# A change to a kernel

A Trainium2 kernel in raw Bass. Each change is traced through the code before it is run; then its result is given, and at the end why.

## The kernel

This version passes the check below. Parts that the changes do not touch are left out, as marked.

~~~python
from contextlib import ExitStack
import numpy as np
import concourse.bass as bass
from concourse import mybir
F32 = mybir.dt.float32
F32R = mybir.dt.float32r
BF16 = mybir.dt.bfloat16
U8 = mybir.dt.uint8
ALU = mybir.AluOpType
ACT = mybir.ActivationFunctionType
AX = mybir.AxisListType
P = 128
B, S, D = 2, 1024, 256
N = B * S
NT = N // P
BT = S // P
DC = D // P
# ... lines 18 to 21 left out
F = 64
EC = 8
# ... lines 24 to 26 left out
MAGIC = 12582912.0
# ... lines 28 to 30 left out
WIDE = 2
# ... lines 32 to 40 left out
        self.eng, self.sem, self.met = eng, signal, {}
    def wait_ge(self, name, value):
        if value > self.met.get(name, 0):
            self.met[name] = value
            self.eng.wait_ge(self.sem(name), value)
class Order:
    def __init__(self):
        self.steps, self.number, self.count = [], {}, {}
    def add(self, *steps):
        for step in steps:
            kind = step[0]
            self.count[kind] = self.count.get(kind, 0) + 1
            self.number[step] = self.count[kind]
            self.steps.append(step)
    def at(self, *step):
        return self.number[step]
    def meet(self):
        self.add(("meet", self.count.get("meet", 0)))
def together(*chains):
    chains = [iter(c) for c in chains]
    while chains:
        for c in list(chains):
            step = next(c, None)
            if step is None:
                chains.remove(c)
            else:
                yield step
def weave(first, second, lead=0, spare=0, heavy=1, cost=1.0):
# ... lines 69 to 90 left out
def norm_chain(L, T):
    if L:
        yield ("r", L, T)
    yield ("stats", L, T)
    yield ("aggr", L, T)
    yield ("unit", L, T)
    if L not in (3, 7):
        yield ("turn", L, T)
        yield ("put", L, T)
    if L == 7:
        yield ("store", T)
def norm_vector(e, w, k):
    sem, at = k.sem, k.order.at
    def src(L, T):
        return k.xt(T) if L == 0 else k.r4[:, lane_of(L, T), :]
    def stats(L, T):
# ... lines 107 to 109 left out
    def aggr(L, T):
        w.wait_ge("ln.stats", at("stats", L, T))
        e.bn_aggr(k.mv[:, lane_of(L, T), :], k.st6[:, lane_of(L, T), :]).then_inc(sem("ln.aggr"), 1)
    def unit(L, T):
        lane = lane_of(L, T)
# ... lines 115 to 122 left out
def norm_pool(e, w, k):
    sem, at = k.sem, k.order.at
    def aggr(L, T):
# ... lines 126 to 131 left out
def norm_tensor(e, w, k):
    sem, at = k.sem, k.order.at
    def turn(L, T):
        lane = lane_of(L, T)
        w.wait_ge("ln.unit", at("unit", L, T))
        bank, name, value = turn_room(k, L, T)
        half = net_half(L, T)
        w.wait_ge(name, value)
        src = k.xs4[:, lane, :] if L in (0, 1) else k.xt(T)
# ... lines 141 to 144 left out
def norm_scalar(e, w, k):
    sem, at = k.sem, k.order.at
    def put(L, T):
        bank, half = turn_room(k, L, T)[0], net_half(L, T)
        w.wait_ge("ln.turn", at("turn", L, BT + T % BT if L in (1, 2) else T))
        if L in (0, 1):
            g = 4 * L
            for c in range(DC):
                m = e.activation(k.XT[:, c, T * P:(T + 1) * P], k.PS[:, bank, half + c * P:half + (c + 1) * P], ACT.Identity,
                                 scale=k.lnc[:, g + c:g + c + 1], bias=k.lnc[:, g + 2 + c:g + 3 + c])
# ... lines 155 to 158 left out
def flips_tensor(e, w, k):
    sem = k.sem
    def flip(n):
        kind, srcs, dst, bank, by = k.flips[n]
# ... lines 163 to 169 left out
        if kind in ("x0", "x0q", "x0k"):
# ... lines 171 to 182 left out
        if kind in ("gate", "up", "down"):
# ... lines 184 to 192 left out
def flip_space(k, n):
    kind, srcs, dst, bank, by = k.flips[n]
    return k.PS[:, bank, :] if srcs[0].dtype == F32 else k.PS[:, bank, :].bitcast(BF16), srcs[0].shape[0], srcs[0].shape[1]
def flip_source(k, n):
    kind, srcs, dst, bank, by = k.flips[n]
    ps, rows_, width = flip_space(k, n)
    src = ps[0:width, 0:len(srcs) * rows_]
    return dst, src.rearrange("p (h v) -> p h v", v=16) if kind in ("x0q", "x0k") else src
def flips_scalar(e, w, k):
    sem, at = k.sem, k.order.at
    def flip(n):
        if k.flips[n][4] != "scalar":
            return
        dst, src = flip_source(k, n)
# ... lines 207 to 212 left out
def flips_vector(e, w, k):
    sem, at = k.sem, k.order.at
    def flip(n):
        if k.flips[n][4] != "vector":
            return
        dst, src = flip_source(k, n)
# ... lines 219 to 245 left out
    k.wr = [sb("t1", [P, EC * D], scope=sc), sb("t2", [P, DC * EC * P], scope=sc)]
# ... lines 247 to 260 left out
def opening_sync(e, w, k):
    sem, a = k.sem, k.a
    def open_():
        e.dma_start(k.X[:, :].rearrange("p (t d) -> p t d", d=D), a["x"].rearrange("b (t p) d -> p (b t) d", p=P)).then_inc(sem("load.x"), 16)
# ... lines 265 to 272 left out
        e.dma_start(k.wr[0][:, :].rearrange("p (c d) -> p c d", c=EC), a["L0_ffn_w1"].rearrange("(c p) d -> p c d", p=P)).then_inc(sem("load.ternary"), 16)
        e.dma_start(k.wr[1][:, :].rearrange("p (c d) -> p c d", c=DC), a["L0_ffn_w2"].rearrange("(c p) d -> p c d", p=P)).then_inc(sem("load.ternary"), 16)
        w.wait_ge("load.x", 16)
    return {"open": open_}
def opening_scalar(e, w, k):
    sem, a = k.sem, k.a
    def open_():
# ... lines 280 to 288 left out
        w.wait_ge("zero", 1)
# ... lines 290 to 304 left out
def opening_vector(e, w, k):
    sem = k.sem
    def open_():
        w.wait_ge("ident", 1)
        e.tensor_copy(k.identb[:, :], k.ident[:, :]).then_inc(sem("identb"), 1)
# ... lines 310 to 317 left out
        e.reciprocal(par[:, 6:7], par[:, 5:6]).then_inc(sem("par.dve"), 1)
# ... lines 319 to 326 left out
        w.wait_ge("zero", 2)
# ... lines 328 to 333 left out
        y.then_inc(sem("x0.ones"), 1)
# ... lines 335 to 341 left out
    def coefficients():
        first = k.sq[:, :, 0, :].rearrange("p s (t j) -> p s t j", j=6)
        second = k.sq[:, :, 1, :].rearrange("p s (t j) -> p s t j", j=6)
        w.wait_ge("rec.zero", 1)
        for dst, col in ((first[:, :, :, 0], 8), (first[:, :, :, 3], 8), (second[:, :, :, 0], 12), (second[:, :, :, 3], 7)):
            e.tensor_scalar(dst, dst, k.par[:, col:col + 1], None, ALU.add)
    return {"open": open_, "spectrum": spectrum, "coefficients": coefficients}
def opening_pool(e, w, k):
    sem = k.sem
    def open_():
        e.memset(k.x0col[:, :], 0.0).then_inc(sem("zero"), 1)
        e.memset(k.ident[:, :], 0.0).then_inc(sem("zeroed"), 1)
        w.wait_ge("zeroed", 1)
        e.affine_select(out=k.ident[:, :], in_=k.ident[:, :], compare_op=ALU.not_equal, fill=1.0,
                        base=0, pattern=[[-1, P]], channel_multiplier=1).then_inc(sem("ident"), 1)
        e.memset(k.ones[:, :], 1.0)
        e.memset(k.neghalf[:, :], -0.5)
        e.memset(k.sq[:, :, :, :], 0.0).then_inc(sem("rec.zero"), 1)
# ... lines 360 to 366 left out
        y.then_inc(sem("zero"), 1)
    return {"open": open_}
def opening_tensor(e, w, k):
    sem = k.sem
    def spectrum(n):
        for b in range(B):
            for part in range(2):
                for c in range(DC):
                    m = e.matmul(k.PS[b * F:(b + 1) * F, 2 * part + n, :], k.wtT[:, c, part * F:(part + 1) * F],
                                 k.XT[:, c, b * S + n * 512:b * S + (n + 1) * 512], start=c == 0, stop=c == DC - 1)
        m.then_inc(sem("spectrum"), 1)
    return {"spectrum": spectrum}
def recurrence_order(k):
    o = k.order
    for d in range(DC):
        for h in range(2):
            k.flip_of("ffn", [k.w1[:, c, d * P:(d + 1) * P] for c in range(4 * h, 4 * h + 4)], k.W1T[:, d, h * 512:(h + 1) * 512], 3 + h, "scalar")
    for n, j in enumerate(range(0, 8, 2)):
        k.flip_of("ffn", [k.w2[:, c, q * P:(q + 1) * P] for q in (j, j + 1) for c in range(2)],
                  k.W2T[:, j:j + 2, :].rearrange("p q d -> p (q d)"), 1 + n % 2, "scalar")
    first = list(range(2, len(k.flips)))
    for b in range(B):
        k.flip_of("context", [k.cm[:, b, c * P:(c + 1) * P] for c in range(DC)], k.ctxT[:, :, b * S2:b * S2 + P], 6 + b, "scalar")
    second = list(range(first[-1] + 1, len(k.flips)))
    for nm in k.x0raw:
        for d in range(DC):
            src = [k.x0raw[nm][:, c, d * P:(d + 1) * P] for c in range(DC)]
            if nm in k.x0P:
                k.flip_of({"Wq": "x0q", "Wk": "x0k"}[nm], src, k.x0P[nm][:, d, :].rearrange("p (h v) -> p h v", v=32)[:, :, 1:17], 5 + d, "scalar")
            else:
                k.flip_of("x0", src, k.x0T[nm][:, d, :], 5 + d, "scalar")
    k.x0flipped = sum(by == "scalar" for *_, by in k.flips)
# ... lines 399 to 405 stand in the diff
                  k.w2i[:, j:j + 2, :].rearrange("p q d -> p (q d)"), 6 + n % 2, "scalar")
    third = list(range(second[-1] + 1, len(k.flips)))
    o.add(*[("flip", n) for n in first])
    o.add(("absolute",))
    o.add(*[("flip", n) for n in second])
    o.add(("tails",))
    o.add(("rec_in", 0), ("rec_in", 1))
    o.add(*[("rec", j) for j in range(30)])
    o.add(("tern_scale",))
    o.add(("rec", 30))
    o.add(("tern_inverse",))
# ... lines 417 to 426 left out
    o.meet()
    k.near_tiles = [b * BT + t for t in range(BT) for b in range(B)]
    needs = {}
    for n, T in enumerate(k.near_tiles):
        needs["n.query", T] = [("put", 2, T)] + ([("r", 3, k.near_tiles[n - 2])] if n > 1 else [])
# ... lines 432 to 456 left out
        self.o, self.needs, self.steps = o, needs, iter(steps)
        self.take()
    def take(self):
        self.left, self.step = next(self.steps, (0, None))
    def offer(self, passed):
        while self.step and all(s in self.o.number for s in self.needs.get(self.step, ())):
# ... lines 463 to 470 left out
def network_chain(t):
    pair = [b * BT + t for b in range(B)]
    def norm(L, gap):
        for kind, wait in (("r", gap), ("stats", 0), ("aggr", 0), ("unit", 5), ("turn", 0), ("put", 0)):
            for i, T in enumerate(pair):
                yield 0 if i else wait, (kind, L, T)
# ... lines 477 to 484 left out
def recurrence_vector(e, w, k):
    sem, at = k.sem, k.order.at
    def tern_scale():
        w.wait_ge("aside", 1)
        e.tensor_scalar(k.wsc[:, 2:4], k.PS[:, 0, 0:2], 1.0 / (D * EC * P), 1e-5, ALU.mult, ALU.max).then_inc(sem("tern.factor"), 1)
    def tern_inverse():
        w.wait_ge("tern.factor", 1)
        e.reciprocal(k.wsc[:, 4:6], k.wsc[:, 2:4]).then_inc(sem("tern.factor"), 1)
    def rec(t):
# ... lines 494 to 504 left out
        e.tensor_scalar(o, bass.AP(k.nx, 2, [[6, P], [0, 2], [3, 2]]), 10.0, -10.0, ALU.min, ALU.max).then_inc(sem("rec.clip"), 1)
# ... lines 506 to 510 left out
    def r(L, T):
        b, t = T // BT, T % BT
        if L == 1:
            w.wait_ge("net.from", at("from", 1, t))
        else:
            w.wait_ge("net.down", at("down", 1, t))
            w.wait_ge("net.bias", at("down", b, t))
        e.scalar_tensor_tensor(k.r4[:, b, :], k.PS[:, 0, b * D:(b + 1) * D], 0.1, k.xt(T), ALU.mult, ALU.add).then_inc(sem("ln.r"), 1)
    return {"tern_scale": tern_scale, "tern_inverse": tern_inverse, "rec": rec, "carry": carry, "r12": r}
def recurrence_tensor(e, w, k):
    sem, at = k.sem, k.order.at
    def absolute():
        w.wait_ge("tern.scalar", 2)
        e.matmul(k.PS[:, 0, 0:2], k.ones[:, :], k.wsc[:, 0:2], start=True, stop=True).then_inc(sem("aside"), 1)
# ... lines 525 to 530 left out
    def from_(b, t):
        w.wait_ge("rec.out", t + 1)
        if t:
            w.wait_ge("ln.put", at("put", 2, BT + t - 1))
        e.matmul(k.PS[:, 0, b * D:(b + 1) * D], k.zs[:, b, :], k.wfT[:, :], start=True, stop=True).then_inc(sem("net.from"), 1)
    def up(t, j):
        for b in range(B):
            w.wait_ge("ln.put", at("put", 1, b * BT + t))
# ... lines 539 to 549 left out
def recurrence_scalar(e, w, k):
    sem, at = k.sem, k.order.at
# ... lines 552 to 576 left out
    def rec_out(c):
# ... lines 578 to 580 left out
        for b in range(B):
            for part in range(2):
                src = k.sq[b * F:(b + 1) * F, c % 2, 1, :].rearrange("p (t j) -> p t j", j=6)
# ... lines 584 to 587 left out
    sem, at = k.sem, k.order.at
# ... lines 589 to 643 left out
def near_tensor(e, w, k):
    sem, at, PS = k.sem, k.order.at, k.PS
# ... lines 646 to 698 left out
    def mix(T):
        n, b = at("n.query", T), T // BT
        w.wait_ge("n.exp", 5 * n)
        w.wait_ge("value.done", B)
        w.wait_ge("x0.ones", 1)
# ... lines 704 to 710 left out
    def spread(T):
        n = at("n.query", T)
        w.wait_ge("n.yS", n)
        for m in range(4):
            y = e.transpose(PS[:, 2 + n % 2, m * P:(m + 1) * P], k.nyS[:, m, :], k.ident[:, :])
        y.then_inc(sem("n.spread"), 1)
# ... lines 717 to 729 left out
def near_scalar(e, w, k):
    sem, at, PS = k.sem, k.order.at, k.PS
    def key(m):
        w.wait_ge("n.key", m + 1)
        w.wait_ge("x0.ones", 1)
        e.activation(k.nkT[:, m, :, 0:S2], PS[:, m, 0:B * S2].rearrange("p (b s) -> p b s", b=B), ACT.Identity, bias=k.x0col[:, 4 + m:5 + m]).then_inc(sem("n.k"), 1)
# ... lines 736 to 757 left out
    def mix(T):
        n = at("n.query", T)
        w.wait_ge("n.mix", n)
        w.wait_ge("n.spread", n - 1)
        e.copy(k.nyS[:, :, :].rearrange("p m q -> p (m q)"), PS[:, 2 + n % 2, :]).then_inc(sem("n.yS"), 1)
    def back(T):
# ... lines 764 to 766 left out
        e.copy(k.nyT[:, :, :].rearrange("p c q -> p (c q)"), PS[:, 2 + n % 2, 0:D]).then_inc(sem("n.yT"), 1)
    return {"n.key": key, "n.query": query, "n.peak": peak, "n.turned": turned, "n.mix": mix, "n.back": back}
def near_vector(e, w, k):
    sem, at, PS = k.sem, k.order.at, k.PS
    def value(b):
        w.wait_ge("n.value", b + 1)
        w.wait_ge("zero", 2)
# ... lines 774 to 779 left out
    def top(T, part):
        n = at("n.query", T)
        w.wait_ge("n.peak", n - 1)
        w.wait_ge("n.score", 2 * n - 1 + part)
        for j in range(4):
            if part:
                dst, src = k.nnm[:, 3, j, 0:1], PS[:, 4 + j, 0:S2]
            else:
                dst, src = k.nnm[:, 0:3, j, 0], PS[:, 4 + j, 0:3 * S2].rearrange("p (m s) -> p m s", m=3)
            e.tensor_reduce(dst, src, AX.X, ALU.max, negate=True).then_inc(sem("n.max"), 1)
    def normal(T):
        n = at("n.query", T)
        own = PS[:, 2 + n % 2, :].rearrange("p (h v) -> p h v", v=32)
        w.wait_ge("n.spread", n)
        w.wait_ge("n.back", n - 1)
        e.reciprocal(k.nrl[:, :], own[:, :, 16]).then_inc(sem("n.rl"), 1)
        w.wait_ge("n.rl", n)
        e.tensor_tensor(k.ny[:, :].rearrange("p (h v) -> p h v", v=16), own[:, :, 0:16], bass.AP(k.nrl, 0, [[H, P], [1, H], [0, 16]]), ALU.mult).then_inc(sem("n.y"), 1)
    def r(L, T):
        n = at("n.query", T)
        w.wait_ge("n.out", n)
        w.wait_ge("n.offset", n)
        e.tensor_tensor(k.r4[:, lane_of(3, T), :], PS[:, 2 + n % 2, D:2 * D], k.xt(T), ALU.add).then_inc(sem("ln.r"), 1)
    return {"n.value": value, "n.top": top, "n.normal": normal, "r3": r}
def near_pool(e, w, k):
    sem, at = k.sem, k.order.at
    def out(T):
        w.wait_ge("ln.put", at("put", 2, T))
        e.tensor_tensor(k.xt(T), k.xt(T), k.x0bo[:, :], ALU.add).then_inc(sem("n.offset"), 1)
    return {"n.out": out}
# ... lines 810 to 999 stand in the diff
        k.WzT = sb("WzT", [P, HP, D], scope=sc)
        k.wqkv = [sb(f"w{n}T", [P, DC, H * 64], scope=inner) for n in "qkv"]
        k.raw = [sb(f"w{n}raw", [64, D * H], scope=lo) for n in "qkv"]
        k.wz = sb("wz", [P, DC, 64 * H], scope=lo)
        k.wzp = sb("wzp", [P, DC, 64 * H], scope=lo)
    k.qT = [sb(f"qT{s}", [P, S], scope=inner) for s in range(2)]
    k.kT = [sb(f"kT{s}", [P, S], scope=inner) for s in range(2)]
    k.V = [sb(f"V{s}", [P, BT, P], scope=inner) for s in range(2)]
    k.px = [sb(f"px{s}", [P, 2, S], scope=inner) for s in range(2)]
    k.pT = [sb(f"pT{s}", [P, 2 * BT, P], scope=inner) for s in range(2)]
# ... lines 1010 to 1013 left out
def causal_order(k):
# ... lines 1015 to 1017 left out
    for m in range(3):
        v = k.raw[m][:, :].rearrange("q (d h) -> q h d", h=H)
        for c in range(DC):
            for hf in range(2):
                k.flip_of("qkv", [v[:, hf * 8 + q, c * P:(c + 1) * P] for q in range(8)], k.wqkv[m][:, c, hf * 512:(hf + 1) * 512], n % 4, ("vector", "scalar")[n % 2])
# ... lines 1023 to 1032 left out
    def tail(b):
        groups = []
        for T in range(b * BT, (b + 1) * BT):
# ... lines 1036 to 1040 left out
    for group in prepare(0):
# ... lines 1042 to 1062 left out
    for step in o.steps:
        ends = []
        if step[0] in ("cq", "ck", "cv"):
# ... lines 1066 to 1083 left out
def causal_groups(qt):
    blocks = [(h, j) for h in (1, 0) for j in range(qt + 1)]
    return [blocks[i:i + 4] for i in range(0, len(blocks), 4)]
def causal_tensor(e, w, k):
    sem, at, PS = k.sem, k.order.at, k.PS
    def cq(u, blk):
        b, pair = u // HP, u % HP
        bank, name, value = k.room["cq", u, blk]
# ... lines 1092 to 1097 left out
        bank, name, value = k.room["ck", u, blk]
# ... lines 1099 to 1102 left out
    def cv(u, hf):
        b, pair = u // HP, u % HP
        bank, name, value = k.room["cv", u, hf]
# ... lines 1106 to 1133 left out
        for i, group in enumerate(causal_groups(qt)):
# ... lines 1135 to 1155 left out
        t, ln = T % BT, T % LANES
        w.wait_ge("c.y", 2 * (T // BT + 1) * HP)
        bank = ln
# ... lines 1159 to 1167 left out
def causal_scalar(e, w, k):
    sem, at, PS = k.sem, k.order.at, k.PS
# ... lines 1170 to 1172 left out
    def cs(u, qt):
        n = at("cs", u, qt) - 1
        width = (qt + 1) * P
        for h in range(2):
            bank = causal_bank(qt, h)
            src = PS[:, bank:bank + 2, :].rearrange("p b q -> p (b q)")[:, 0:width] if width > 512 else PS[:, bank, 0:width]
# ... lines 1179 to 1185 left out
        for i, group in enumerate(causal_groups(qt)):
# ... lines 1187 to 1195 left out
def causal_vector(e, w, k):
    sem, at, PS = k.sem, k.order.at, k.PS
# ... lines 1198 to 1204 left out
    def cv(u, hf):
        w.wait_ge("c.vmm", at("cv", u, hf))
        e.tensor_copy(k.V[u % 2][:, hf * 4:hf * 4 + 4, :].rearrange("p j v -> p (j v)"), PS[:, k.room["cv", u, hf][0], :]).then_inc(sem("c.v"), 1)
    def cs(u, qt):
        n = at("cs", u, qt) - 1
        width = (qt + 1) * P
        for h in range(2):
            bank = causal_bank(qt, h)
            src = PS[:, bank:bank + 2, :].rearrange("p b q -> p (b q)")[:, 0:width] if width > 512 else PS[:, bank, 0:width]
# ... lines 1214 to 1218 left out
        for i, group in enumerate(causal_groups(qt)):
# ... lines 1220 to 1233 left out
        ln = T % LANES
# ... lines 1235 to 1238 left out
    sem, at = k.sem, k.order.at
# ... lines 1240 to 1250 left out
    sem, a = k.sem, k.a
# ... lines 1252 to 1265 left out
    k.xqT = sb("xqT", [P, HP, P], scope=sc)
# ... lines 1267 to 1312 left out
    T = NT - 1
# ... lines 1314 to 1317 left out
    for step in k.order.steps:
# ... lines 1319 to 1329 left out
def cross_tensor(e, w, k):
    sem, at, PS = k.sem, k.order.at, k.PS
# ... lines 1332 to 1337 left out
    def value(b, p0):
        n = at("x.value", b, p0)
        w.wait_ge("value.done", B + n - 2)
# ... lines 1341 to 1350 left out
    def query(g, hf):
        if g == 0:
            w.wait_ge("value.done", 3 * B)
        bank, name, value = k.xroom["x.query", g, hf]
        w.wait_ge(name, value)
        project("q", g, hf, bank).then_inc(sem("x.query"), 1)
# ... lines 1357 to 1366 left out
    def turn(g, n):
        bank, name, value = k.xroom["x.turn", g, n]
        w.wait_ge("x.normal", at("x.normal", g, n // 2 if n < 4 else 1))
        w.wait_ge(name, value)
        for q in range(4):
            src = k.xPm[:, 4 * n + q, :] if n < 4 else k.xPt[:, 4 * q:4 * q + 4, :].rearrange("p h j -> p (h j)")
            y = e.transpose(PS[:, bank, q * P:(q + 1) * P], src, k.ident[:, :])
        y.then_inc(sem("x.turn"), 1)
    def gate(g, hf):
        bank, name, value = k.xroom["x.gate", g, hf]
        w.wait_ge(name, value)
        project("g", g, hf, bank).then_inc(sem("x.gate"), 1)
    def mix(g, hf):
        b = g // BT
        bank, name, value = k.xroom["x.mix", g, hf]
# ... lines 1382 to 1391 left out
    def out(g):
        w.wait_ge("x.y", at("x.mix", g, 1))
        if g:
            w.wait_ge("ln.r", at("r", 6, g - 1))
            w.wait_ge("ln.put", at("put", 6, g - 1))
# ... lines 1397 to 1400 left out
def cross_scalar(e, w, k):
    sem, at, PS = k.sem, k.order.at, k.PS
# ... lines 1403 to 1405 left out
    def key(m):
        w.wait_ge("x.key", m + 1)
        e.copy(k.xkT[:, m, :], PS[:, m % 4, 0:B * S2]).then_inc(sem("x.kT"), 1)
    def query(g, hf):
        w.wait_ge("x.query", at("x.query", g, hf))
        e.mul(k.xqT[:, 4 * hf:4 * hf + 4, :].rearrange("p m q -> p (m q)"), PS[:, k.xroom["x.query", g, hf][0], :], 0.125).then_inc(sem("x.qT"), 1)
    def score(g, n):
        if g:
            w.wait_ge("x.normal", at("x.normal", g - 1, n > 0))
        for p in range(2):
            w.wait_ge("x.max", score_count(k, g, n, p))
            for h in score_heads(n, p):
                y = e.activation(k.xS[:, h, :], k.xS[:, h, :], ACT.Exp, scale=-1.0, bias=k.xnm[:, h:h + 1], accum_out=k.xsm[:, h:h + 1])
            y.then_inc(sem("x.exp"), 1)
    def turn(g, n):
        if n % 2:
            w.wait_ge("x.turn", at("x.turn", g, n))
            e.copy(k.xPT[:, 4 * n:4 * n + 4, :].rearrange("p n q -> p (n q)"), PS[:, k.xroom["x.turn", g, n][0], :]).then_inc(sem("x.pT.scalar"), 1)
    def gate(g, hf):
        bank = k.xroom["x.gate", g, hf][0]
        w.wait_ge("x.gate", at("x.gate", g, hf))
        if g:
            w.wait_ge("x.y", at("x.mix", g - 1, hf))
        for q in range(4):
            m = 4 * hf + q
            y = e.activation(k.xgT[:, m, :], PS[:, bank, q * P:(q + 1) * P], ACT.Tanh, scale=0.5, bias=k.x1gb[:, m:m + 1])
        y.then_inc(sem("x.gT"), 1)
    return {"x.setup": setup, "x.key": key, "x.query": query, "x.score": score, "x.turn": turn, "x.gate": gate}
def cross_vector(e, w, k):
    sem, at, PS = k.sem, k.order.at, k.PS
    def value(b, p0):
# ... lines 1437 to 1443 stand in the diff
        e.tensor_copy(k.xV[b][:, p0:p0 + 512], PS[:, bank, :])
        tails = PS[0:KT, bank + 1, :].rearrange("p (h v) -> p h v", v=64)
        for j in range(4):
            m0, col = (h0 + j) // 2, j % 2 * 64
            y = e.tensor_copy(k.xVt[b][32 * j:32 * j + KT, m0:m0 + 3:2, col:col + 64], tails[:, j:8:4, :])
        y.then_inc(sem("value.done"), 1)
    def score(g, n):
        w.wait_ge("x.score", at("x.score", g, n))
        w.wait_ge(f"x.load{g % 2}", 32 * (g // 2 + 1))
        if g:
            w.wait_ge("x.normal", at("x.normal", g - 1, n > 0))
# ... lines 1455 to 1459 left out
    def normal(g, hh):
# ... lines 1461 to 1464 left out
        e.reciprocal(k.xrl[:, h0:h0 + 8], k.xsm[:, h0:h0 + 8])
# ... lines 1466 to 1470 left out
    def mix(g, hf):
        w.wait_ge("x.mix", at("x.mix", g, hf))
        w.wait_ge("x.gT", at("x.gate", g, hf))
        blocks = slice(4 * hf, 4 * hf + 4)
        e.scalar_tensor_tensor(k.xyT[:, blocks, :].rearrange("p m q -> p (m q)"), k.xgT[:, blocks, :].rearrange("p m q -> p (m q)"), 1.0,
                               PS[:, k.xroom["x.mix", g, hf][0], :], ALU.add, ALU.mult).then_inc(sem("x.y"), 1)
    def r(L, T):
        w.wait_ge("x.out", at("x.out", T))
        w.wait_ge("x.offset", at("x.out", T))
        e.scalar_tensor_tensor(k.r4[:, 0, :], PS[:, 7, D:2 * D], 0.5, k.xt(T), ALU.mult, ALU.add).then_inc(sem("ln.r"), 1)
    return {"x.value": value, "x.score": score, "x.normal": normal, "x.turn": turn, "x.mix": mix, "r6": r}
def cross_pool(e, w, k):
    sem, at = k.sem, k.order.at
    def setup():
# ... lines 1485 to 1487 left out
        y.then_inc(sem("zero"), 1)
# ... lines 1489 to 1496 left out
    def out(g):
        e.tensor_tensor(k.xt(g), k.xt(g), k.x1bo[:, :], ALU.add).then_inc(sem("x.offset"), 1)
    return {"x.setup": setup, "x.normal": normal, "x.out": out}
def cross_sync(e, w, k):
    sem, a, at = k.sem, k.a, k.order.at
# ... lines 1502 to 1563 left out
def swiglu_sync(e, w, k):
    sem, a, at = k.sem, k.a, k.order.at
# ... lines 1566 to 1569 left out
    def store(T):
        w.wait_ge("ln.unit", at("unit", 7, T))
        e.dma_start(k.out.rearrange("b s d -> (b s) d")[T * P:(T + 1) * P, :], k.xs4[:, lane_of(7, T), :]).then_inc(sem(f"store{T % LANES}"), 16)
    def end():
        for lane in range(LANES):
            w.wait_ge(f"store{lane}", 16 * NT // LANES)
    return {"f.load": load, "store": store, "end": end}
def swiglu_vector(e, w, k):
    sem, at, PS = k.sem, k.order.at, k.PS
# ... lines 1579 to 1581 left out
    def weight(n):
# ... lines 1583 to 1598 left out
    def absmax():
# ... lines 1600 to 1602 left out
    def step(n):
# ... lines 1604 to 1608 left out
        e.reciprocal(k.stp[:, 2 * n + 1:2 * n + 2], k.stp[:, 2 * n:2 * n + 1]).then_inc(sem("f.step"), 1)
        w.wait_ge("f.step", 2 * n + 2)
    def quantise(n, src, dst, name, i):
        e.tensor_scalar(src, src, k.stp[:, 2 * n + 1:2 * n + 2], MAGIC, ALU.mult, ALU.add).then_inc(sem(name), 1)
        w.wait_ge(name, i)
        return e.tensor_scalar(dst, src, MAGIC, k.stp[:, 2 * n:2 * n + 1], ALU.subtract, ALU.mult)
# ... lines 1615 to 1617 left out
    def mm(i, s, m):
        n = at("f.mm", i, s, m)
        w.wait_ge("f.copy", n)
        j = s * IC + m
        e.tensor_reduce(k.mx[:, j:j + 1], PS[:, (n - 1) % 4, :], AX.X, ALU.max, apply_absolute_value=True).then_inc(sem("f.max"), 1)
    def most(i, s):
        n = at("f.most", i, s)
        w.wait_ge("f.max", at("f.mm", i, s, IC - 1))
        e.tensor_reduce(k.mx[:, 12 + s:13 + s], k.mx[:, s * IC:(s + 1) * IC], AX.X, ALU.max).then_inc(sem("f.most2"), 1)
        w.wait_ge("f.most2", n)
        w.wait_ge("f.acc", n)
        e.tensor_tensor(k.acc[:, 1 + s:2 + s], k.acc[:, 1 + s:2 + s], k.mx[:, 12 + s:13 + s], ALU.max).then_inc(sem("f.acc"), 1)
    def greatest(n, x, i):
        w.wait_ge("f.value", i)
        e.tensor_reduce(k.mx[:, 14:15], x, AX.XY, ALU.max, apply_absolute_value=True).then_inc(sem("f.most3"), 1)
# ... lines 1633 to 1635 left out
    def gating(i):
        quantise(2, blk(k.G, i), blk(k.G, i), "f.q2", i + 1).then_inc(sem("f.gate"), 1)
        quantise(1, blk(k.U, i), blk(k.U, i), "f.q1", i + 1)
        w.wait_ge("f.sigmoid", i + 1)
        e.tensor_scalar(k.sg[:, :, :], k.sg[:, :, :], 65536.0, MAGIC, ALU.mult, ALU.add).then_inc(sem("f.sg"), 1)
        w.wait_ge("f.sg", 2 * i + 1)
        e.tensor_scalar(k.sg[:, :, :], k.sg[:, :, :], MAGIC + 65535.0, MAGIC, ALU.min, ALU.subtract).then_inc(sem("f.sg"), 1)
# ... lines 1643 to 1645 left out
    def product(i):
        quantise(3, blk(k.G, i), blk(k.G, i), "f.q3", i + 1).then_inc(sem("f.gated"), 1)
# ... lines 1648 to 1650 left out
    def round_(T):
        if T >= LANES:
            w.wait_ge("f.down", at("f.down", T - LANES))
        quantise(4, k.G[:, :, T * P:(T + 1) * P], k.oq[:, T % LANES, :, :], "f.q4", at("f.round", T)).then_inc(sem("f.round"), 1)
    def r(L, T):
        w.wait_ge("f.down", at("f.down", T))
        e.tensor_tensor(k.r4[:, T % LANES, :], PS[:, T % LANES, 0:D], k.xt(T), ALU.add).then_inc(sem("ln.r"), 1)
    return {"f.weight": weight, "f.absmax": absmax, "f.step": step, "f.input": input_, "f.mm": mm, "f.most": most, "f.gating": gating,
            "f.product": product, "f.round": round_, "r7": r}
def swiglu_tensor(e, w, k):
    sem, at, PS = k.sem, k.order.at, k.PS
    def step(n):
        w.wait_ge("f.acc", (2, 10, 10, 14, 18)[n])
        w.wait_ge("f.step", 2 * n)
        e.transpose(PS[0:1, 7, 0:P], k.acc[:, n:n + 1], k.ident[:, :]).then_inc(sem("f.whole"), 1)
        w.wait_ge("f.most", n + 1)
        e.matmul(PS[:, 7, P:P + 1], k.ones[0:1, :], k.gm[0:1, n:n + 1], start=True, stop=True).then_inc(sem("f.whole"), 1)
    def mm(i, s, m):
# ... lines 1669 to 1672 left out
        x.then_inc(sem("f.mm"), 1)
    def down(T):
        ln = T % LANES
        w.wait_ge("f.round", at("f.round", T))
# ... lines 1677 to 1682 left out
def swiglu_scalar(e, w, k):
    sem, at, PS = k.sem, k.order.at, k.PS
    def mm(i, s, m):
        n = at("f.mm", i, s, m)
        w.wait_ge("f.mm", n)
        e.copy((k.U, k.G)[s][:, m, i * 512:(i + 1) * 512], PS[:, (n - 1) % 4, :]).then_inc(sem("f.copy"), 1)
# ... lines 1689 to 1693 left out
def walk(e, w, k, steps):
    for step in k.order.steps:
        kind, key = step[0], step[1:]
        if kind == "meet":
            e.drain().then_inc(k.sem("meet"), 1)
            w.wait_ge("meet", 5 * (key[0] + 1))
        elif kind in steps:
# ... lines 1701 to 1723 left out
def build(nc, a, out):
    ctx = ExitStack()
    with ctx:
        ctx.enter_context(nc.allow_non_contiguous_dma(reason="small vectors, read as columns"))
        k = Kernel()
        k.a, k.out, k.sem, k.order = a, out, Signals(nc, ctx), Order()
        k.flips = []
        def sb(name, shape, dt=F32, scope=None):
            return (scope or ctx).enter_context(nc.sbuf_tensor(name, shape, dt))
        k.PS = ctx.enter_context(nc.psum_tensor("PS", [P, 8, 512], F32))
        k.X = sb("X", [P, NT * D])
        k.XT = sb("XT", [P, DC, N])
        k.ident = sb("ident", [P, P])
        k.ones = sb("ones", [P, P])
        k.neghalf = sb("neghalf", [P, 1])
        k.r4 = sb("r4", [P, LANES, D])
        k.xs4 = sb("xs4", [P, LANES, D])
        k.st6 = sb("st6", [P, LANES, 6])
        k.mv = sb("mv", [P, LANES, 2])
        k.rstd = sb("rstd", [P, LANES, 2])
        k.ctxT = sb("ctxT", [P, DC, B * S2])
        k.magic = sb("magic", [P, 2])
        k.identb = sb("identb", [P, P], BF16)
# ... lines 1747 to 1753 stand in the diff
        with ExitStack() as sc:
            opening_tiles(k, sb, sc)
            near_weights(k, sb, sc)
            near_tiles(k, sb, sc)
        opening_order(k)
        recurrence_order(k)
        for t in range(BT):
            for b in range(B):
                for L in (1, 2):
                    k.room["turn", L, b * BT + t] = (0, "ln.r", k.order.at("r", L, BT + t))
# ... lines 1764 to 1766 left out
        early.close()
# ... lines 1768 to 1779 left out
        for step in k.order.steps:
            if step[0] == "turn":
                lane = lane_of(step[1], step[2])
# ... lines 1783 to 1785 left out
        for step in k.order.steps:
# ... lines 1787 to 1817 left out
~~~

## The check

Each version is built for the chip and then run in the instruction-level simulator with its race detector on. The run must end, and the outputs must be finite and agree with the reference within bounds. A version can fail by a data race, a semaphore race, a deadlock, NaN or inf, wrong values, a read of memory that it has not written, or a refusal by the build. The simulator fills memory that was never written with NaN and refuses most reads of bytes that still belong to an earlier tile.

## Change 1, to the kernel above

~~~diff
--- before.py
+++ after.py
@@ -399,7 +399,7 @@
     v = k.wi[0][:, :].rearrange("p (c d) -> p c d", c=EC)
     for d in range(DC):
         for h in range(2):
-            k.flip_of("w1i", [v[:, c, d * P:(d + 1) * P] for c in range(4 * h, 4 * h + 4)], k.w1i[:, d, h * 512:(h + 1) * 512], 6 + h, "scalar")
+            k.flip_of("w1i", [v[:, c, d * P:(d + 1) * P] for c in range(4 * h, 4 * h + 4)], k.w1f[:, d, h * 512:(h + 1) * 512], 6 + h, "scalar")
     v = k.wi[1][:, :].rearrange("p (c d) -> p c d", c=DC)
     for n, j in enumerate(range(0, EC, 2)):
         k.flip_of("w2i", [v[:, c, q * P:(q + 1) * P] for q in (j, j + 1) for c in range(DC)],
@@ -810,190 +810,195 @@
 def ternary_tiles(k, sb, sc):
     k.hb = sb("hb", [P, EC, B, S + 2], scope=sc)
     k.cw = sb("cw", [P, EC, 4], scope=sc)
-    k.am = sb("am", [P, WIDE], scope=sc)
-    k.s4 = sb("s4", [P, WIDE, 4], scope=sc)
-    k.dqb = sb("dqb", [P, WIDE, P], scope=sc)
-    k.rsb = sb("rsb", [P, WIDE, P], scope=sc)
+    k.s1 = sb("s1", [P, 2, 4, 4], scope=sc)
+    k.s2 = sb("s2", [P, 2, 4, 4], scope=sc)
+    k.tqT = sb("tqT", [P, 2, DC, 512], scope=sc)
+    k.cv = sb("cv", [P, RING, 512], scope=sc)
+    k.tp = sb("tp", [P, 512], scope=sc)
     k.hs = sb("hs", [P, 2, EC, 512], scope=sc)
-    k.cv = sb("cv", [P, 4, 512], scope=sc)
+    k.mxt = sb("mxt", [P, 512], scope=sc)
+    k.dg = sb("dg", [P, 4, P], scope=sc)
+    k.rsb = sb("rsb", [P, 512], scope=sc)
     k.hm_ = sb("hm_", [P, WIDE, EC, P], scope=sc)
-    k.xi = sb("xi", [P, WIDE, D], BF16, scope=sc)
-    k.xiT = sb("xiT", [P, WIDE, DC, P], BF16, scope=sc)
     k.hq = sb("hq", [P, WIDE, EC, P], BF16, scope=sc)
+RING = 10
 def ternary_order(k):
     o = k.order
-    def first(T):
-        for kind in ("t1.absmax", "t1.floor", "t1.steps", "t1.inverse", "t1.scale", "t1.round", "t1.turn", "t1.spread"):
-            yield (kind, T)
-        yield ("t1.mm", T, 0)
-        yield ("t1.mm", T, 1)
-    def convolution(b, part):
-        for j0 in range(0, EC, 4):
-            yield from together(*[[(f"t2.conv{n}", b, part, j) for n in range(4)] for j in range(j0, j0 + 4)])
-    def lane(b, part, ln):
-        for q in range(ln, 4, WIDE):
-            T = b * BT + part * 4 + q
-            for kind in ("t2.turn", "t2.absmax", "t2.floor", "t2.steps", "t2.inverse", "t2.spread", "t2.scale", "t2.round", "t2.mm"):
-                yield (kind, T)
-            yield from norm_chain(4, T)
+    blocks = NT // 4
+    def quantise(u):
+        return [[("t1.steps", u)]] + [[("t1.scale", T), ("t1.round", T)] for T in range(4 * u, 4 * u + 4)] + [[("t1.turn", u, 0), ("t1.turn", u, 1)]]
+    def finish(u):
+        tiles = range(4 * u, 4 * u + 4)
+        groups = [[], [("t2.max", u)], [("t2.across", u)], [("t2.steps", u), ("t2.diag", u), ("t2.spread", u)]]
+        parts = [[[("t2.scale", T)], [("t2.round", T), ("t2.mm", T)], [("r", 4, T), ("stats", 4, T), ("aggr", 4, T)], [("unit", 4, T), ("turn", 4, T), ("put", 4, T)]] for T in tiles]
+        for n in range(len(tiles) + 3):
+            groups.append([step for i in range(len(tiles)) if 0 <= n - i < 4 for step in parts[i][n - i]])
+        return groups
     o.add(("taps",))
-    for T in range(0, NT, WIDE):
-        o.add(*together(*[first(T + ln) for ln in range(WIDE)]))
-    o.meet()
-    for b in range(B):
-        o.add(*convolution(b, 0))
-        o.add(*together(*[lane(b, 0, ln) for ln in range(WIDE)], convolution(b, 1)))
-        o.add(*together(*[lane(b, 1, ln) for ln in range(WIDE)]))
+    for group in quantise(0):
+        o.add(*group)
+    ahead, behind = [], []
+    for p in range(blocks + 2):
+        if p + 1 < blocks:
+            ahead = quantise(p + 1)
+        if 0 <= p - 2 < blocks:
+            behind = [a + b for a, b in zip(behind + [[]] * len(finish(p - 2)), finish(p - 2))]
+        for j in range(EC):
+            if p < blocks:
+                o.add(("t1.mm", p, j))
+            n = EC * (p - 1) + j - 1
+            if 0 <= n < EC * blocks:
+                o.add(("t2.conv", n // EC, n % EC))
+            if j > 1 and ahead:
+                o.add(*ahead.pop(0))
+            if behind:
+                o.add(*behind.pop(0))
+    for group in behind:
+        o.add(*group)
     o.meet()
 def ternary_vector(e, w, k):
-    sem, at = k.sem, k.order.at
-    def absmax1(T):
-        e.tensor_reduce(k.am[:, T % 2:T % 2 + 1], k.xt(T), AX.X, ALU.max, apply_absolute_value=True).then_inc(sem("t.absmax"), 1)
-    def absmax2(T):
-        ln = T % 2
-        w.wait_ge("t2.turn", at("t2.turn", T))
-        e.tensor_reduce(k.am[:, ln:ln + 1], k.PS[:, 2 * ln:2 * ln + 2, :], AX.XY, ALU.max, apply_absolute_value=True).then_inc(sem("t.absmax"), 1)
-    def floor_(T, n):
-        w.wait_ge("t.absmax", n)
-        e.tensor_scalar(k.s4[:, T % 2, 0:1], k.am[:, T % 2:T % 2 + 1], 1e-5, None, ALU.max).then_inc(sem("t.floor"), 1)
-    def steps(T, n, wcol):
-        s4 = k.s4[:, T % 2, :]
-        w.wait_ge("t.floor", n)
-        e.reciprocal(s4[:, 1:2], s4[:, 0:1]).then_inc(sem("t.reciprocal"), 1)
-        e.tensor_scalar(s4[:, 3:4], s4[:, 0:1], wcol, 1.0 / 127.0, ALU.mult, ALU.mult).then_inc(sem("t.step"), 1)
-    def inverse(T, n):
-        s4 = k.s4[:, T % 2, :]
-        w.wait_ge("t.reciprocal", n)
-        e.tensor_scalar(s4[:, 2:3], s4[:, 1:2], 127.0, None, ALU.mult).then_inc(sem("t.inverse"), 1)
+    sem, at, PS = k.sem, k.order.at, k.PS
+    def small(name, u, s, src, weight):
+        e.tensor_reduce(s[:, 0, :], src, AX.X, ALU.max, apply_absolute_value=True).then_inc(sem(name), 1)
+        w.wait_ge(name, 5 * u + 1)
+        e.tensor_scalar(s[:, 0, :], s[:, 0, :], 1e-5, None, ALU.max).then_inc(sem(name), 1)
+        w.wait_ge(name, 5 * u + 2)
+        e.reciprocal(s[:, 1, :], s[:, 0, :]).then_inc(sem(name), 1)
+        e.tensor_scalar(s[:, 3, :], s[:, 0, :], weight, 1.0 / 127.0, ALU.mult, ALU.mult).then_inc(sem(name), 1)
+        w.wait_ge(name, 5 * u + 3)
+        e.tensor_scalar(s[:, 2, :], s[:, 1, :], 127.0, None, ALU.mult).then_inc(sem(name), 1)
+    def steps1(u):
+        small("t1.small", u, k.s1[:, u % 2, :, :], k.X[:, 4 * u * D:4 * (u + 1) * D].rearrange("p (t d) -> p t d", t=4), k.wsc[:, 2:3])
     def scale1(T):
-        w.wait_ge("t.inverse", at("t1.inverse", T))
-        e.tensor_scalar(k.r4[:, T % 2, :], k.xt(T), k.s4[:, T % 2, 2:3], MAGIC, ALU.mult, ALU.add).then_inc(sem("t1.scale"), 1)
+        w.wait_ge("t1.small", 5 * (T // 4 + 1))
+        if T >= 4:
+            w.wait_ge("t1.turn", at("t1.turn", T // 4 - 1, T % 4 // 2))
+        e.tensor_scalar(k.xs4[:, T % 4, :], k.xt(T), k.s1[:, T // 4 % 2, 2, T % 4:T % 4 + 1], MAGIC, ALU.mult, ALU.add).then_inc(sem("t1.scale"), 1)
     def round1(T):
-        w.wait_ge("t1.scale", at("t1.scale", T))
-        w.wait_ge("t1.turn", at("t1.turn", T) - 2)
-        e.tensor_scalar(k.xi[:, T % 2, :], k.r4[:, T % 2, :], MAGIC, None, ALU.subtract).then_inc(sem("t1.round"), 1)
-    def spread(T, n, col):
-        w.wait_ge("t.spread", n - 2)
-        e.tensor_scalar(k.dqb[:, T % 2, :], k.ones[:, :], k.s4[:, T % 2, col:col + 1], None, ALU.mult).then_inc(sem("t.diag"), 1)
-    def spread1(T):
-        w.wait_ge("t.step", at("t1.steps", T))
-        spread(T, at("t1.spread", T), 3)
-    def spread2(T):
-        w.wait_ge("t.inverse", NT + at("t2.inverse", T))
-        spread(T, NT + at("t2.spread", T), 2)
-    def mm1(T, hf):
-        b, t, ln = T // BT, T % BT, T % 2
-        w.wait_ge("t1.mm", at("t1.mm", T, hf))
-        w.wait_ge("t.rsb", at("t1.spread", T))
-        e.tensor_tensor(k.hb[:, hf * 4:hf * 4 + 4, b, 1 + t * P:1 + (t + 1) * P], k.PS[:, 2 * ln + hf, :].rearrange("p (j q) -> p j q", q=P),
-                        bass.AP(k.rsb, ln * P, [[WIDE * P, P], [0, 4], [1, P]]), ALU.mult).then_inc(sem("t1.hb"), 1)
-    def tap(b, part, j, n):
-        return k.hb[:, j, b, part * 512 + n:part * 512 + n + 512]
-    def conv1(b, part, j):
-        w.wait_ge("t2.conv", at("t2.conv0", b, part, j))
-        w.wait_ge("load.ternary", 64)
-        y = k.cv[:, j % 4, :]
-        e.scalar_tensor_tensor(y, tap(b, part, j, 0), k.cw[:, j, 0:1], y, ALU.mult, ALU.add).then_inc(sem("t2.conv1"), 1)
-    def conv2(b, part, j):
-        w.wait_ge("t2.conv1", at("t2.conv1", b, part, j))
-        y = k.cv[:, j % 4, :]
-        e.scalar_tensor_tensor(y, tap(b, part, j, 2), k.cw[:, j, 2:3], y, ALU.mult, ALU.add).then_inc(sem("t2.conv2"), 1)
-    def hs(T):
-        q = T % 4
-        return k.hs[:, T % BT // 4, :, q * P:(q + 1) * P]
-    def scale2(T):
-        ln = T % 2
-        w.wait_ge("t.rsb", NT + at("t2.spread", T))
-        e.tensor_tensor(k.hm_[:, ln, :, :], hs(T), bass.AP(k.rsb, ln * P, [[WIDE * P, P], [0, EC], [1, P]]), ALU.mult).then_inc(sem("t2.scale"), 1)
+        w.wait_ge("t1.scale", T + 1)
+        e.tensor_scalar(k.xs4[:, T % 4, :], k.xs4[:, T % 4, :], MAGIC, k.s1[:, T // 4 % 2, 3, T % 4:T % 4 + 1], ALU.subtract, ALU.mult).then_inc(sem("t1.round"), 1)
+    def conv(u, j):
+        n = EC * u + j + 1
+        y = k.cv[:, n % RING, :]
+        w.wait_ge("zero", 3)
+        w.wait_ge("t1.tap", n)
+        e.scalar_tensor_tensor(y, tap(k, u, j, 0), k.cw[:, j, 0:1], y, ALU.mult, ALU.add).then_inc(sem("t2.before"), 1)
+        if j % 4 == 0:
+            w.wait_ge("t2.before", n)
+            if u % 2 == 0:
+                w.wait_ge("t1.hb", n + EC)
+            e.scalar_tensor_tensor(y, tap(k, u, j, 2), k.cw[:, j, 2:3], y, ALU.mult, ALU.add).then_inc(sem("t2.after.vector"), 1)
+    def most(u):
+        w.wait_ge("t2.silu", EC * (u + 1))
+        w.wait_ge("t2.across", u)
+        e.tensor_reduce(k.mxt[:, :], k.hs[:, u % 2, :, :].rearrange("p j q -> p q j"), AX.X, ALU.max, apply_absolute_value=True).then_inc(sem("t2.max"), 1)
+    def steps2(u):
+        w.wait_ge("t2.across", u + 1)
+        small("t2.small", u, k.s2[:, u % 2, :, :], PS[:, 3, :].rearrange("p (t q) -> p t q", t=4), k.wsc[:, 3:4])
+    def diag(u):
+        w.wait_ge("t2.small", 5 * (u + 1))
+        w.wait_ge("t2.spread", u)
+        inverse = bass.AP(k.s2, (u % 2 * 4 + 2) * 4, [[32, P], [1, 4], [0, P]])
+        e.tensor_tensor(k.dg[:, :, :], bass.AP(k.ident, 0, [[P, P], [0, 4], [1, P]]), inverse, ALU.mult).then_inc(sem("t2.diag"), 1)
     def round2(T):
-        w.wait_ge("t2.scale", at("t2.scale", T))
-        w.wait_ge("t2.mm", at("t2.mm", T) - 2)
+        w.wait_ge("t2.scale", T + 1)
+        w.wait_ge("t2.mm", T - 1)
         e.tensor_scalar(k.hq[:, T % 2, :, :], k.hm_[:, T % 2, :, :], MAGIC, MAGIC, ALU.add, ALU.subtract).then_inc(sem("t2.round"), 1)
     def r(L, T):
-        w.wait_ge("t2.mm", at("t2.mm", T))
-        w.wait_ge("t.step", NT + at("t2.steps", T))
-        e.scalar_tensor_tensor(k.r4[:, T % 2, :], k.PS[:, 4 + T % 2, D:2 * D], k.s4[:, T % 2, 3:4], k.xt(T), ALU.mult, ALU.add).then_inc(sem("ln.r"), 1)
-    return {"t1.absmax": absmax1, "t2.absmax": absmax2,
-            "t1.floor": lambda T: floor_(T, at("t1.floor", T)), "t2.floor": lambda T: floor_(T, NT + at("t2.floor", T)),
-            "t1.steps": lambda T: steps(T, at("t1.steps", T), k.wsc[:, 2:3]), "t2.steps": lambda T: steps(T, NT + at("t2.steps", T), k.wsc[:, 3:4]),
-            "t1.inverse": lambda T: inverse(T, at("t1.inverse", T)), "t2.inverse": lambda T: inverse(T, NT + at("t2.inverse", T)),
-            "t1.scale": scale1, "t1.round": round1, "t1.spread": spread1, "t2.spread": spread2, "t1.mm": mm1,
-            "t2.conv1": conv1, "t2.conv2": conv2, "t2.scale": scale2, "t2.round": round2, "r4": r}
+        w.wait_ge("t2.mm", T + 1)
+        e.scalar_tensor_tensor(k.r4[:, T % 2, :], PS[:, 4 + T % 2, 0:D], k.s2[:, T // 4 % 2, 3, T % 4:T % 4 + 1], k.xt(T), ALU.mult, ALU.add).then_inc(sem("ln.r"), 1)
+    return {"t1.steps": steps1, "t1.scale": scale1, "t1.round": round1, "t2.conv": conv, "t2.max": most, "t2.steps": steps2, "t2.diag": diag, "t2.round": round2, "r4": r}
+def pool_taps(u, j):
+    return EC * 3 // 4 * u + j - j // 4
+def tap(k, u, j, n):
+    return k.hb[:, j, u // 2, u % 2 * 512 + n:u % 2 * 512 + n + 512]
 def ternary_tensor(e, w, k):
     sem, at, PS = k.sem, k.order.at, k.PS
-    def turn1(T):
-        ln = T % 2
-        w.wait_ge("t1.round", at("t1.round", T))
-        w.wait_ge("t1.xiT", at("t1.turn", T) - 2)
+    def turn1(u, hf):
+        w.wait_ge("t1.round", 4 * u + 2 * hf + 2)
+        w.wait_ge("t1.xqT", at("t1.turn", u, hf) - 1)
         for c in range(DC):
-            m = e.transpose(PS[:, 4 + ln, 0:P].bitcast(BF16)[:, c * P:(c + 1) * P], k.xi[:, ln, c * P:(c + 1) * P], k.identb[:, :])
+            for q in range(2):
+                m = e.transpose(PS[:, 2, (2 * c + q) * P:(2 * c + q + 1) * P], k.xs4[:, 2 * hf + q, c * P:(c + 1) * P], k.ident[:, :])
         m.then_inc(sem("t1.turn"), 1)
-    def spread(T, n, bank):
-        w.wait_ge("t.diag", n)
-        w.wait_ge("t.rsb", n - 2)
-        e.matmul(PS[:, bank, 0:P], k.dqb[:, T % 2, :], k.ident[:, :], start=True, stop=True).then_inc(sem("t.spread"), 1)
-    def mm1(T, hf):
-        ln = T % 2
-        w.wait_ge("t1.xiT", at("t1.turn", T))
-        w.wait_ge("t1.hb", at("t1.mm", T, hf) - 4)
-        for n in range(4):
-            j = hf * 4 + n
-            for c in range(DC):
-                m = e.matmul(PS[:, 2 * ln + hf, n * P:(n + 1) * P], k.w1i[:, c, j * P:(j + 1) * P], k.xiT[:, ln, c, :], start=c == 0, stop=c == DC - 1)
+    def mm1(u, j):
+        n = EC * u + j + 1
+        w.wait_ge("t1.xqT", 2 * u + 2)
+        w.wait_ge("t1.tap", n - 2)
+        for c in range(DC):
+            m = e.matmul(PS[:, n % 2, :], k.w1f[:, c, j * P:(j + 1) * P], k.tqT[:, u % 2, c, :], start=c == 0, stop=c == DC - 1)
         m.then_inc(sem("t1.mm"), 1)
-    def turn2(T):
-        ln, q = T % 2, T % 4
-        part = T % BT // 4
-        w.wait_ge("t2.silu", at("t2.conv3", T // BT, part, EC - 1))
-        if at("t2.turn", T) > 2:
-            w.wait_ge("t.absmax", NT + at("t2.turn", T) - 2)
+    def across(u):
+        w.wait_ge("t2.max", u + 1)
+        w.wait_ge("t2.rsb", u)
+        for q in range(4):
+            m = e.transpose(PS[:, 3, q * P:(q + 1) * P], k.mxt[:, q * P:(q + 1) * P], k.ident[:, :])
+        m.then_inc(sem("t2.across"), 1)
+    def spread(u):
+        w.wait_ge("t2.diag", u + 1)
+        e.matmul(PS[:, 3, :], k.ones[:, :], k.dg[:, :, :].rearrange("p t q -> p (t q)"), start=True, stop=True).then_inc(sem("t2.spread"), 1)
+    def mm2(T):
+        w.wait_ge("t2.round", T + 1)
+        if T >= 2:
+            w.wait_ge("ln.r", at("r", 4, T - 2))
         for j in range(EC):
-            m = e.transpose(PS[:, 2 * ln + j // 4, (j % 4) * P:(j % 4 + 1) * P], k.hs[:, part, j, q * P:(q + 1) * P], k.ident[:, :])
-        m.then_inc(sem("t2.turn"), 1)
-    def mm2(T):
-        ln = T % 2
-        w.wait_ge("t2.round", at("t2.round", T))
-        if at("t2.mm", T) > 2:
-            w.wait_ge("ln.r", at("r", 4, T) - 2)
-        for j in range(EC):
-            m = e.matmul(PS[:, 4 + ln, D:2 * D], k.hq[:, ln, j, :], k.w2i[:, j, :], start=j == 0, stop=j == EC - 1)
+            m = e.matmul(PS[:, 4 + T % 2, 0:D], k.hq[:, T % 2, j, :], k.w2i[:, j, :], start=j == 0, stop=j == EC - 1)
         m.then_inc(sem("t2.mm"), 1)
-    return {"t1.turn": turn1, "t1.spread": lambda T: spread(T, at("t1.spread", T), 6 + T % 2),
-            "t2.spread": lambda T: spread(T, NT + at("t2.spread", T), 4 + T % 2), "t1.mm": mm1, "t2.turn": turn2, "t2.mm": mm2}
+    return {"t1.turn": turn1, "t1.mm": mm1, "t2.across": across, "t2.spread": spread, "t2.mm": mm2}
 def ternary_scalar(e, w, k):
-    sem, at, a = k.sem, k.order.at, k.a
+    sem, at, a, PS = k.sem, k.order.at, k.a, k.PS
     def taps():
         e.dma_start(k.cw[:, :, 0:3], a["L0_ffn_conv_w"].rearrange("(c p) o t -> p c (o t)", p=P)).then_inc(sem("load.ternary"), 16)
         e.dma_start(k.cw[:, :, 3], a["L0_ffn_conv_b"].rearrange("(c p) -> p c", p=P)).then_inc(sem("load.ternary"), 16)
-    def turn1(T):
-        ln = T % 2
-        w.wait_ge("t1.turn", at("t1.turn", T))
-        if T >= 2:
-            w.wait_ge("t1.mm", at("t1.mm", T - 2, 1))
-        e.copy(k.xiT[:, ln, :, :].rearrange("p c q -> p (c q)"), k.PS[:, 4 + ln, 0:P].bitcast(BF16)).then_inc(sem("t1.xiT"), 1)
-    def spread1(T):
-        w.wait_ge("t.spread", at("t1.spread", T))
-        if T >= 2:
-            w.wait_ge("t1.hb", at("t1.mm", T - 2, 1))
-        e.copy(k.rsb[:, T % 2, :], k.PS[:, 6 + T % 2, 0:P]).then_inc(sem("t.rsb"), 1)
-    def spread2(T):
-        w.wait_ge("t.spread", NT + at("t2.spread", T))
-        w.wait_ge("t2.scale", at("t2.spread", T) - 2)
-        e.copy(k.rsb[:, T % 2, :], k.PS[:, 4 + T % 2, 0:P]).then_inc(sem("t.rsb"), 1)
-    def conv0(b, part, j):
+    def turn1(u, hf):
+        w.wait_ge("t1.turn", at("t1.turn", u, hf))
+        if u >= 2:
+            w.wait_ge("t1.mm", EC * (u - 1))
+        e.copy(k.tqT[:, u % 2, :, hf * 256:(hf + 1) * 256], PS[:, 2, :].rearrange("p (c q) -> p c q", c=DC)).then_inc(sem("t1.xqT"), 1)
+    def mm1(u, j):
+        n = EC * u + j + 1
         w.wait_ge("load.ternary", 64)
-        w.wait_ge("t2.silu", at("t2.conv0", b, part, j) - 4)
-        e.activation(k.cv[:, j % 4, :], k.hb[:, j, b, part * 512 + 1:part * 512 + 513], ACT.Identity, scale=k.cw[:, j, 1:2], bias=k.cw[:, j, 3:4]).then_inc(sem("t2.conv"), 1)
-    def conv3(b, part, j):
-        w.wait_ge("t2.conv2", at("t2.conv2", b, part, j))
-        if b:
-            w.wait_ge("t2.scale", at("t2.scale", (b - 1) * BT + part * 4 + 3))
-        e.activation(k.hs[:, part, j, :], k.cv[:, j % 4, :], ACT.Silu).then_inc(sem("t2.silu"), 1)
-    return {"taps": taps, "t1.turn": turn1, "t1.spread": spread1, "t2.spread": spread2, "t2.conv0": conv0, "t2.conv3": conv3}
+        w.wait_ge("t1.mm", n)
+        e.copy(tap(k, u, j, 1), PS[:, n % 2, :]).then_inc(sem("t1.hb"), 1)
+        w.wait_ge("t2.silu", n - RING)
+        e.activation(k.cv[:, n % RING, :], PS[:, n % 2, :], ACT.Identity, scale=k.cw[:, j, 1:2], bias=k.cw[:, j, 3:4]).then_inc(sem("t1.tap"), 1)
+    def conv(u, j):
+        n = EC * u + j + 1
+        if j % 4 == 0:
+            w.wait_ge("t2.after.vector", EC // 4 * u + j // 4 + 1)
+        else:
+            w.wait_ge("t2.after.pool", pool_taps(u, j))
+        if u >= 2:
+            w.wait_ge("t2.scale", 4 * (u - 1))
+        e.activation(k.hs[:, u % 2, j, :], k.cv[:, n % RING, :], ACT.Silu).then_inc(sem("t2.silu"), 1)
+    def spread(u):
+        w.wait_ge("t2.spread", u + 1)
+        w.wait_ge("t2.scale", 4 * u)
+        e.copy(k.rsb[:, :], PS[:, 3, :]).then_inc(sem("t2.rsb"), 1)
+    return {"taps": taps, "t1.turn": turn1, "t1.mm": mm1, "t2.conv": conv, "t2.spread": spread}
 def ternary_pool(e, w, k):
+    sem, at = k.sem, k.order.at
     def taps():
-        e.memset(k.hb[:, :, :, 0:S + 2:S + 1], 0.0)
-    return {"taps": taps}
+        e.memset(k.hb[:, :, :, 0:S + 2:S + 1], 0.0).then_inc(sem("zero"), 1)
+    def conv(u, j):
+        if j % 4 == 0:
+            return
+        n = EC * u + j + 1
+        y = k.cv[:, n % RING, :]
+        if u % 2 == 0:
+            w.wait_ge("t1.hb", n + EC)
+        w.wait_ge("zero", 3)
+        w.wait_ge("t2.after.pool", pool_taps(u, j) - 1)
+        e.tensor_tensor(k.tp[:, :], tap(k, u, j, 2), k.cw[:, j, 2:3].to_broadcast([P, 512]), ALU.mult).then_inc(sem("t2.product"), 1)
+        w.wait_ge("t2.before", n)
+        w.wait_ge("t2.product", pool_taps(u, j))
+        e.tensor_tensor(y, y, k.tp[:, :], ALU.add).then_inc(sem("t2.after.pool"), 1)
+    def scale2(T):
+        u, q = T // 4, T % 4
+        w.wait_ge("t2.rsb", u + 1)
+        w.wait_ge("t2.round", T - 1)
+        e.tensor_tensor(k.hm_[:, T % 2, :, :], k.hs[:, u % 2, :, q * P:(q + 1) * P], bass.AP(k.rsb, q * P, [[512, P], [0, EC], [1, P]]), ALU.mult).then_inc(sem("t2.scale"), 1)
+    return {"taps": taps, "t2.conv": conv, "t2.scale": scale2}
 def causal_tiles(k, sb, sc, inner):
     with ExitStack() as lo:
         k.YT = sb("YT", [P, HP, S], scope=sc)
@@ -1437,7 +1442,7 @@
         n, h0 = at("x.value", b, p0), p0 // 64
         bank = 4 + 2 * (n % 2)
         w.wait_ge("x.value", n)
-        w.wait_ge("zero", 3)
+        w.wait_ge("zero", 4)
         if p0 == 0 and b == 0:
             w.wait_ge("load.x1", 16 * 7)
             e.tensor_scalar(k.x1gb[:, :], k.x1gb[:, :], 0.5, None, ALU.mult)
@@ -1747,7 +1752,7 @@
         k.xt = lambda T: k.X[:, T * D:(T + 1) * D]
         k.flip_of = lambda *entry: k.flips.append(entry)
         early = ctx.enter_context(ExitStack())
-        k.w1i = sb("w1i", [P, DC, EC * P], BF16, scope=early)
+        k.w1f = sb("w1f", [P, DC, EC * P], scope=early)
         k.w2i = sb("w2i", [P, EC, D], BF16, scope=early)
         k.wsc = sb("wsc", [P, 8], scope=early)
         k.room = {}
~~~

### Trace

1. Inventory of the hunks.
- `recurrence_order`: the "w1i" flips land in `k.w1f` instead of `k.w1i`; banks 6 and 7 are unchanged.
- `ternary_tiles`: `am`, `s4`, `dqb`, `xi`, `xiT` go; `s1`, `s2`, `tqT`, `tp`, `mxt`, `dg` come; `cv` grows to 10 slots, `rsb` to 512 columns.
- `ternary_order`: four blocks of 512 tokens in a software pipeline; the inner meet goes.
- Vector, tensor, scalar and pool handlers are rewritten. Banks 0/1 hold mm1, 2 the turn, 3 across/spread, 4/5 mm2 in columns 0:D.
- The pool `taps` now increments "zero"; the cross `value` waits for 4.
- `build`: `w1f` is F32, 8192 bytes per partition where `w1i` took 4096.

2. The flip. The scalar engine drains PSUM to `w1f`; a float32 destination in SBUF is legal for it. mm1 then pairs `w1f` with `tqT`, both F32, 512 columns, which is one bank. The meaning holds: `round1` gives (q − MAGIC) times s[3] = max·weight/127, so the product is already dequantised. The turn puts c at (2c+q)·P, and `"p (c q) -> p c q"` with q = 256 matches.

3. Space. Ternary tiles: hb 65664, cw 128, s1+s2 256, tqT 8192, cv 20480, tp 2048, hs 32768, mxt 2048, dg 2048, rsb 2048, hm_ 8192, hq 4096 = 147968. Visible long-lived tiles (X, XT, ident, ones, r4, xs4, w1f, w2i, small ones) add about 57000, giving near 205000 of about 212,800. The opening phase grows by 4096, but its total cannot be formed from the printed lines.

4. Order by hand. blocks = 4, p runs 0..5. mm1(p,j) has number 8p+j+1. The conv added after it has number 8(p−1)+j. `quantise(1)` has 6 groups, popped at p=0, j=2..7, so both turns precede mm1(1,0). `finish(u)` has 4+7 = 11 groups; 8 are popped at p=u+2 and 3 merge with the next block's first three. After p=5 the remaining groups are added. conv index 31 falls at p=5, j=0, before `t2.max` 3 at j=1.

5. Is the `cv` ring a deadlock? Scalar mm1 waits `t2.silu` ≥ n−10 = 8(p−1)+j−1. The silu last placed before it on the same queue has exactly that number. Example p=1, j=2: n=11 needs silu 1; conv number 1 was placed at j=1. Not a cycle. The slot is also free by then, as silu 1 read slot 1 last.

6. Can tap 2 read past what is written? For even u the slice is columns 2..513, and 513 belongs to the next block. `wait_ge("t1.hb", n + EC)` covers it; at conv number 8(p−1)+j it asks for 8p+j, and mm1 already stands at 8p+j+1. At u=2, j=7: needs 32 = mm1(3,7), placed at p=3.

7. For odd u the pool handler has no `t1` wait before reading 514..1025. Is that a race? In block u−1 the pool waited for `t1.hb` ≥ 8(u−1)+j+1+8 = 8u+j+1 for the same j, which is block u's own number. The bytes are covered. Column 1025 comes from the memset, and `wait_ge("zero", 3)` stands for vector and pool. Tap 0 of odd u reads column 512 from block u−1, older than `t1.tap` n.

8. `cw` is read by the pool without a wait on "load.ternary". Scalar waits for 64 before the copy that raises `t1.hb`, and the pool's first conv waits `t1.hb` ≥ 10. The four loads give 64. Vector gets it through `t1.tap`.

9. Conv counts. `t2.before` rises once per n on vector. After.vector: 2u+j//4+1, so j=0,4 give 2u+1, 2u+2. `pool_taps`: 6u + 1,2,3,4,5,6 for j=1,2,3,5,6,7. `tp` is reused after `t2.after.pool` ≥ that minus 1, and the second add waits for `t2.product` and `t2.before`. Pool operands all lie in SBUF.

10. Input quantisation. `small` increments five times: reduce, floor, reciprocal, step, inverse; each read waits for its count. `scale1` waits 5(u+1), and for `t1.turn` of the previous block's same half before overwriting `xs4`. `turn1` on scalar waits `t1.mm` 8(u−1), the last reader of that `tqT` half; mm1 waits `t1.xqT` 2u+2. Bank n%2 waits `t1.tap` n−2, raised after both scalar reads.

11. Does norm 4 touch `xs4` beside the transposes? `src = k.xs4[...] if L in (0, 1) else k.xt(T)` says L=4's result is in `xt`. Lines 115 to 122, which write it, are left out; the visible reader points to `xt`, whose `scale1` read comes blocks earlier on vector.

12. Bank 3. Across waits `t2.max` u+1 and `t2.rsb` u; `small` reads after across; spread waits `t2.diag`, which waits `small` 5(u+1); scalar copies, then the next across. No two engines overlap. The diag offset (u%2·4+2)·4 with row 32 hits s2[u%2,2,:]. ones.T @ dg gives each token's inverse on every partition. `mxt` waits `t2.across` u, `dg` waits `t2.spread` u, `rsb` waits `t2.scale` 4u.

13. Tail. `hm_` waits `t2.round` T−1, `hq` waits `t2.mm` T−1, bank 4+T%2 waits r(4,T−2). In group n the steps run unit(T), r(T+1), mm(T+2), so r(T+2) waits for mm(T+2), which stands on tensor behind turn(T), and turn(T) waited for unit(T): the two `r4` lanes suffice. `hs` of u≥2 waits `t2.scale` 4(u−1), which implies the max read too. s2's other parity is untouched while r reads.

14. Where does norm 4's turn write? The room lines are left out and unchanged. The old mm2 also wrote banks 4/5 without waiting for `ln.put`, and the old spread wrote columns 0:P there, so a turn in those banks would have collided already. The new tensor writes reach no bank from 6 up.

15. "zero": opening raises 2, taps 3, cross setup 4; the wait for 4 matches. All increments come from the pool. Other high waits, if any, are unseen.

16. Weighing. Every wait points at an earlier or the same step, so no cycle is expected. The riskiest new access is the pool's tap 2 of odd blocks, closed by `w.wait_ge("t1.hb", n + EC)` in the even block before. Remaining risk lies in left-out lines: space in the opening phase, `unit`, and turn rooms. The forecast is a pass.

Verdict before the run: it passes the check (chance of passing: 80 in 100).

### Result

The version passed the check. It also gave the right result on a Trainium2 chip.

## Why change 1 passed

A near version failed with a data race:

~~~text
RaceCondition: Single-core race (core 0)
READ(hb) without proper synchronization with prior op WRITE(hb) which is Pool instruction #214, but this READ is only synchronized with Pool instructions through #213.
Prior Instruction I-21734 :  PL Memset wait:S[meet]>=25 out=[dt.float32@hb_set:[[16416, 128], [1026, 16], [1025, 2]]] mode=Const constant=0  update:S[zero]++1
[cut]
~~~

From that version to this one:

~~~diff
--- before.py
+++ after.py
@@ -881,4 +881,5 @@
         n = EC * u + j + 1
         y = k.cv[:, n % RING, :]
+        w.wait_ge("zero", 3)
         w.wait_ge("t1.tap", n)
         e.scalar_tensor_tensor(y, tap(k, u, j, 0), k.cw[:, j, 0:1], y, ALU.mult, ALU.add).then_inc(sem("t2.before"), 1)
@@ -987,4 +988,5 @@
         if u % 2 == 0:
             w.wait_ge("t1.hb", n + EC)
+        w.wait_ge("zero", 3)
         w.wait_ge("t2.after.pool", pool_taps(u, j) - 1)
         e.tensor_tensor(k.tp[:, :], tap(k, u, j, 2), k.cw[:, j, 2:3].to_broadcast([P, 512]), ALU.mult).then_inc(sem("t2.product"), 1)
~~~

The delicate bytes are the two pad columns of `hb`. Pool writes columns 0 and 1025 in `taps` with one memset. Scalar's `tap(k, u, j, 1)` copies cover 1..512 and 513..1024, so the first counts of `t1.hb` and `t1.tap` come from work that does not depend on that memset. Only from `t1.hb` 12 and `t1.tap` 12 on does Scalar's wait for `t2.after.pool` 1, in its own `conv` before `t2.silu` 2, bring in a Pool instruction placed after it. Tap 0 of an even block reads column 0, and tap 2 of an odd block reads column 1025.

The near version lacked `w.wait_ge("zero", 3)` in both `conv` handlers. Its message names the memset I-21734, Pool instruction #214, whose output has steps 1026 and 1025 and which raises `zero`. It says a READ(hb) was synchronised only through #213. The cut text hides the reader. It is likely Vector's first tap 0, ordered by `w.wait_ge("t1.tap", n)` alone. Whether the Pool hunk is needed by itself was not run.

The opening raises `zero` to 2 and `taps` to 3, so the wait covers exactly this memset. The message and the code give the deciding rule: a read needs waits or an explicit drain that cover every writer of its bytes.

The interior columns hold through `w.wait_ge("t1.hb", n + EC)`: an odd block's own number 8u+j+1 was already awaited in the even block before. The ring holds through `w.wait_ge("t2.silu", n - RING)`.

The trace in hindsight. The forecast was right. Step 7 decided it: it named column 1025, its memset, and the wait for 3 on both Vector and Pool. It did not name column 0, the even-block edge. Steps 5, 6 and 9 closed the ring, the interior columns and the tap counts. 

Steps 3, 11, 13 and 14 leaned on left-out lines: the opening space, `unit`, the lanes and the turn rooms. Step 14 inferred the rooms from the earlier version's success. The pass settles those doubts for this version: it built, and neither a collision nor a lane reuse was reported. The chip's right result is a separate run.

To carry over. When a barrier is removed and a convolution is pipelined against its producer, check the pad columns separately: their memset has a different writer from the interior, so the producer's semaphore does not cover it unless the producer's own waits already bring it in.
